# A change to a kernel

A Trainium2 kernel in raw Bass. Each change is traced through the code before it is run; then its result is given, and at the end why.

## The inputs

The reference program's inputs, by name, type and shape:

~~~text
x: float32 [32, 128, 128]
ctx_1024: float32 [32, 128, 128]
g_xattn: float32 [4]
g_ffn: float32 [4]
L0_xattn_Wq: float32 [128, 1024]
L0_xattn_bq: float32 [1024]
L0_xattn_Wk: float32 [128, 1024]
L0_xattn_bk: float32 [1024]
L0_xattn_Wv: float32 [128, 1024]
L0_xattn_bv: float32 [1024]
L0_xattn_Wo: float32 [1024, 128]
L0_xattn_bo: float32 [128]
L0_ffn_gate_w: float32 [8, 128]
L0_ffn_w1: float32 [8, 128, 128]
L0_ffn_b1: float32 [8, 128]
L0_ffn_w2: float32 [8, 128, 128]
L0_ffn_b2: float32 [8, 128]
L0_ffn_w3: float32 [8, 128, 128]
L0_ffn_b3: float32 [8, 128]
L0_ffn_sw1: float32 [256, 128]
L0_ffn_sw2: float32 [256, 128]
L0_ffn_sw3: float32 [128, 256]
L1_xattn_igate_kernel: float32 [384, 4]
L1_xattn_igate_bias: float32 [4]
L1_xattn_fgate_kernel: float32 [384, 4]
L1_xattn_fgate_bias: float32 [4]
L1_xattn_rms_scale: float32 [32]
L1_ffn_gate_w: float32 [8, 128]
L1_ffn_lb_bias: float32 [8]
L1_ffn_expert_gate_w: float32 [8, 64, 128]
L1_ffn_expert_up_w: float32 [8, 64, 128]
L1_ffn_expert_down_w: float32 [8, 128, 64]
L1_ffn_shared_gate_w: float32 [128, 128]
L1_ffn_shared_up_w: float32 [128, 128]
L1_ffn_shared_down_w: float32 [128, 128]
L2_xattn_ln_m_g: float32 [128]
L2_xattn_ln_m_b: float32 [128]
L2_xattn_ln_l_g: float32 [128]
L2_xattn_ln_l_b: float32 [128]
L2_xattn_Wq: float32 [128, 1024]
L2_xattn_Wkv: float32 [128, 2048]
L2_xattn_Wout: float32 [1024, 128]
L2_ffn_router_w: float32 [8, 128]
L2_ffn_router_b: float32 [8]
L2_ffn_fc1_w: float32 [8, 512, 128]
L2_ffn_fc1_b: float32 [8, 512]
L2_ffn_fc2_w: float32 [8, 128, 512]
L2_ffn_fc2_b: float32 [8, 128]
L2_ffn_layer_scale: float32 [8, 128]
L3_xattn_Wq: float32 [128, 128]
L3_xattn_Wk: float32 [128, 128]
L3_ffn_ln1_weight: float32 [128]
L3_ffn_ln1_bias: float32 [128]
L3_ffn_ln2_weight: float32 [128]
L3_ffn_ln2_bias: float32 [128]
L3_ffn_qkv_weight: float32 [192, 128]
L3_ffn_proj_weight: float32 [128, 128]
L3_ffn_router_weight: float32 [128, 8]
L3_ffn_moe_w1: float32 [8, 128, 256]
L3_ffn_moe_w2: float32 [8, 256, 128]
~~~

## The kernel

This version passes the check below. Parts that the changes do not touch are left out, as marked.

~~~python
from contextlib import ExitStack
import numpy as np
import concourse.bass as bass
from concourse import mybir
F32 = mybir.dt.float32
BF16 = mybir.dt.bfloat16
ALU = mybir.AluOpType
ACT = mybir.ActivationFunctionType
AX = mybir.AxisListType
ds = bass.ds
P = 128
NB = 32
D = 128
G4 = 4
NG = NB // G4
# ... lines 16 to 19 left out
    def __init__(self, eng, sem, base=0):
        self.eng, self.sem, self.base, self.n = eng, sem, base, 0
# ... lines 22 to 38 left out
class Space:
    def __init__(self, nc, ctx, name, k=None):
        self.nc, self.ctx, self.name = nc, ctx, name
# ... lines 42 to 46 left out
    def sb(self, name, shape, dt=F32):
        return self.ctx.enter_context(self.nc.sbuf_tensor(f"{self.name}_{name}", shape, dt))
    def ps(self, name, shape, dt=F32):
        return self.ctx.enter_context(self.nc.psum_tensor(f"{self.name}_{name}_ps", shape, dt))
    def sem(self, name):
        sem = self.sem_ctx.enter_context(self.nc.semaphore(f"{self.name}_{name}"))
        if self.sem_ctx is not self.ctx:
            self.stage.sems.append(sem)
        return sem
# ... lines 56 to 62 left out
    def _(sp):
        for sem in last:
            sp.sem_clear(sem)
# ... lines 66 to 76 left out
    def wait(self, eng):
        eng.wait_ge(self.arrived, 16 * len(self.loads))
class KeysAhead:
    def __init__(self, s, k, tiles, banks, slots):
        self.k, self.tiles, self.banks = k, tiles, banks
        self.kept = [s.sb(f"keys_kept{i}", [P, BANK]) for i in range(slots)]
        self.projected, self.taken = s.sem("keys_projected"), s.sem("keys_taken")
        self.stored = [s.sem(f"keys_stored{i}") for i in range(slots)]
    def project(self, pe, i):
        if i >= len(self.banks):
            pe.wait_ge(self.taken, i - len(self.banks) + 1)
        at = self.tiles[i] * P
# ... lines 89 to 137 left out
    f.norms = f.add(s.sb("l2_norms", [P, 4])[:, :], d["L2_norms"])
# ... lines 139 to 151 left out
    f.norms = f.add(s.sb("l3_norms", [P, 4])[:, :], d["L3_norms"])
# ... lines 153 to 158 left out
    f.rows = f.add(part(0, NB, D), d["ctx"].rearrange("b p d -> p b d"))
def row_moments(dve, link, k, some):
    late = k.late
    dif, mean, var, veps, veps2 = (t[:, some] for t in (late.dif, late.mean, late.var, late.veps, late.veps2))
    even_mean, even_m2, odd_mean, odd_m2 = (k.stats[:, some, i] for i in (1, 2, 4, 5))
# ... lines 164 to 177 left out
def normalise_twice(nc, k, name, gains, gain, shift):
    with ExitStack() as ctx:
        s = Space(nc, ctx, name, k)
        late = k.late
        mean, rstd, rstd2 = late.mean, late.rstd, late.rstd2
        halves = [slice(0, NB // 2), slice(NB // 2, NB)]
        kept_by_act = 4
        shift_by = s.sb("shift_by", [P, NB])
# ... lines 186 to 195 stand in the diff
                def make_shift(h):
                    dve.wait_ge(late.rstd_ready, 2 * h + 2)
                    dve.scalar_tensor_tensor(out=shift_by[:, halves[h]], in0=mean[:, halves[h]], scalar=-1.0,
                                             in1=rstd[:, halves[h]], op0=ALU.mult, op1=ALU.mult).then_inc(shift_ready, 1)
                link(dve.bn_stats(k.stats[:, NB - 1, :], k.x[:, NB - 1, :]))
                row_moments(dve, link, k, halves[1])
                make_shift(0)
                for g in range(NG):
# ... lines 204 to 207 left out
                    for j in range(G4):
                        t = g * G4 + j
                        dve.tensor_scalar(stage[g % 2][:, j, :], k.x[:, t, :], mean[:, t:t + 1], rstd2[:, t:t + 1],
                                          ALU.subtract, ALU.mult).then_inc(normed, 1)
# ... lines 212 to 218 stand in the diff
                    pe.wait_ge(normed, (g + 1) * G4)
                    if g >= BANKS:
                        pe.wait_ge(evacuated, g - BANKS + 1)
                    for j in range(G4):
                        ins = pe.transpose(turned_ps[g % BANKS][:, j * P:(j + 1) * P], stage[g % 2][:, j, :], k.ident[:, :])
                    ins.then_inc(turned, 1)
            @block.scalar
            def _(act):
                gains.wait(act)
                act.wait_ge(shift_ready, 1)
# ... lines 229 to 235 stand in the diff
                                   scale=gain, bias=shift).then_inc(evacuated, 1)
                keep_some(0)
                for g in range(NG):
                    if 1 <= g < kept_by_act:
                        keep_some(g)
                    take(g)
            @block.gpsimd
            def _(pool):
                row_powers(pool, k, halves[1], 2)
def normalise(nc, k, name, source="x", twice=False, gain=None, shift=None, gate_w=None, logits=None, arriving=None,
              fetch=(), gains=None, attended=None):
    with ExitStack() as ctx:
        s = Space(nc, ctx, name, k)
        raw = {"x": k.x, "rows": k.rows}[source]
        stats = s.sb("stats", [P, NB, 6])
        mean, var, dif, rstd, rstd2, veps, veps2, shift_by = (s.sb(n, [P, NB]) for n in (
# ... lines 252 to 254 left out
        scale = rstd2 if twice else rstd
        by_act = () if twice else (3,)
        kept_by_act = 5
# ... lines 258 to 264 left out
        (chain, veps_ready, rstd_ready, normed, act_normed, turned, evacuated, logit_mm, logit_out, stats_done,
         apart, mean_ready, shift_ready, rows_kept) = (s.sem(n) for n in (
             "chain", "veps_ready", "rstd_ready", "normed", "act_normed", "turned", "evacuated", "logit_mm", "logit_out",
             "stats_done", "apart", "mean_ready", "shift_ready", "rows_kept"))
        if attended is not None:
            joined, x_joined = s.sem("joined"), s.sem("x_joined")
# ... lines 271 to 273 left out
        with nc.Block() as block:
            zero_last_stage(block, k)
            @block.sync
            def _(sp):
                if arriving is not None:
                    for i, arrived in enumerate(arriving):
                        some = slice(i * NB // 4, (i + 1) * NB // 4)
                        sp.dma_start(k.x[:, some, :], k.d["x"][some].rearrange("b p d -> p b d")).then_inc(arrived, 16)
                    sp.dma_start(gates_raw[:, 0:4], k.d["g_xattn"].partition_broadcast(P)).then_inc(gates_in, 16)
                    sp.dma_start(gates_raw[:, 4:8], k.d["g_ffn"].partition_broadcast(P)).then_inc(gates_in, 16)
                    k.gates_fetch.start(sp)
                for f in fetch:
                    f.start(sp)
            @block.vector
            def _(dve):
                link = Chain(dve, chain)
                for h, half in enumerate(halves):
                    if attended is not None:
                        for g in range(half.start // G4, half.stop // G4):
                            tiles = slice(g * G4, g * G4 + G4)
                            dve.tensor_tensor(k.rows[:, tiles, :], k.rows[:, tiles, :], attended[:, tiles, :], ALU.add
                                              ).then_inc(joined, 1)
# ... lines 296 to 301 left out
                    even_mean, even_m2, odd_mean, odd_m2 = (stats[:, half, i] for i in (1, 2, 4, 5))
# ... lines 303 to 333 left out
                if attended is not None:
                    for g in range(NG):
                        tiles = slice(g * G4, g * G4 + G4)
# ... lines 337 to 345 left out
            def _(pe):
# ... lines 347 to 355 left out
                def route(g):
                    pe.wait_ge(evacuated, g + 1)
                    for t in range(g * G4, (g + 1) * G4):
                        at = t % (NB // 2)
                        ins = pe.matmul(logit_ps[t // (NB // 2)][:, at * E:(at + 1) * E], k.cols[:, t * P:(t + 1) * P],
                                        gate_w, start=True, stop=True)
# ... lines 362 to 373 left out
            def _(act):
                if gain is not None:
                    gains.wait(act)
# ... lines 377 to 379 left out
                def keep_some(g):
                    act.wait_ge(shift_ready, g // (NG // 2) + 1)
                    for t in range(g * G4, (g + 1) * G4):
                        act.activation(k.rows[:, t, :], raw[:, t, :], ACT.Identity, scale=rstd[:, t:t + 1],
                                       bias=shift_by[:, t:t + 1]).then_inc(rows_kept, 1)
                def norm_some(g):
                    act.wait_ge(shift_ready, g // (NG // 2) + 1)
                    if g >= 2:
                        act.wait_ge(turned, g - 1)
                    for j in by_act:
                        t = g * G4 + j
                        act.activation(stage[g % 2][:, j, :], raw[:, t, :], ACT.Identity, scale=scale[:, t:t + 1],
                                       bias=shift_by[:, t:t + 1]).then_inc(act_normed, 1)
                def take(g):
                    act.wait_ge(turned, g + 1)
                    place = k.cols[:, g * BANK:(g + 1) * BANK]
                    if gain is None:
                        act.activation(place, turned_ps[g % BANKS][:, :], ACT.Copy).then_inc(evacuated, 1)
                    else:
                        act.activation(place, turned_ps[g % BANKS][:, :], ACT.Identity, scale=gain, bias=shift
                                       ).then_inc(evacuated, 1)
# ... lines 401 to 408 left out
            def _(pool):
# ... lines 410 to 424 left out
                for h, half in enumerate(halves):
                    pool.wait_ge(veps_ready, h * powers + 1)
                    pool.tensor_tensor(rstd[:, half], veps[:, half], k.neg_half[:, half], ALU.pow).then_inc(rstd_ready, 1)
                    if twice:
                        pool.wait_ge(veps_ready, (h + 1) * powers)
# ... lines 430 to 436 stand in the diff
        s = Space(nc, ctx, name, k)
        mean, var, dif, scale, veps, shift_by = (s.sb(n, [P, NB]) for n in ("mean", "var", "dif", "scale", "veps", "shift_by"))
        parts = [slice(i, i + 2 * G4) for i in range(0, NB, 2 * G4)]
        by_act = (0, 3) if gain is None else (3,)
# ... lines 441 to 443 left out
        WARM = 0 if gate_w is None else 24
# ... lines 445 to 447 left out
        (chain, veps_ready, rstd_ready, scale_ready, normed, act_normed, turned, evacuated, logit_mm, logit_out) = (
            s.sem(n) for n in ("chain", "veps_ready", "rstd_ready", "scale_ready", "normed", "act_normed", "turned",
                               "evacuated", "logit_mm", "logit_out"))
        def normed_at(g):
            return k.rows[:, g * G4:(g + 1) * G4, :] if keep_rows else stage[g % 2][:, :, :]
        with nc.Block() as block:
            zero_last_stage(block, k)
            @block.sync
            def _(sp):
                for f in fetch:
                    f.start(sp)
# ... lines 459 to 465 stand in the diff
                link(dve.scalar_tensor_tensor(out=dif[:, :], in0=dif[:, :], scalar=0.25, in1=dif[:, :],
                                              op0=ALU.mult, op1=ALU.mult))
                link(dve.tensor_scalar(mean[:, :], mean[:, :], 0.5, None, ALU.mult))
# ... lines 469 to 475 left out
                for g in range(NG):
                    if g % 2 == 0:
                        some = parts[g // 2]
                        dve.wait_ge(rstd_ready, g // 2 + 1)
                        dve.scalar_tensor_tensor(out=shift_by[:, some], in0=mean[:, some], scalar=-1.0,
                                                 in1=scale[:, some], op0=ALU.mult, op1=ALU.mult).then_inc(scale_ready, 1)
                    if not keep_rows and g >= 2:
# ... lines 483 to 489 stand in the diff
                        dve.wait_ge(logit_mm, NG // 2 * (half + 1))
                        dve.tensor_copy(logits[:, half * NB // 2:(half + 1) * NB // 2, :],
# ... lines 492 to 494 left out
            def _(pe):
                def turn(g):
                    pe.wait_ge(normed, (g + 1) * len(by_dve))
                    pe.wait_ge(act_normed, (g + 1) * len(by_act))
                    if g >= BANKS:
                        pe.wait_ge(evacuated, g - BANKS + 1)
# ... lines 501 to 503 left out
                def route(g):
                    pe.wait_ge(evacuated, g + 1)
                    for t in range(g * G4, (g + 1) * G4):
                        at = t % (NB // 2)
                        ins = pe.matmul(logit_ps[t // (NB // 2)][:, at * E:(at + 1) * E], columns[:, t * P:(t + 1) * P],
                                        gate_w, start=True, stop=True)
# ... lines 510 to 513 left out
                for g in range(NG):
                    turn(g)
                    if gate_w is not None and g:
                        route(g - 1)
                if gate_w is not None:
# ... lines 519 to 525 stand in the diff
                    if not keep_rows and g >= 2:
# ... lines 527 to 533 stand in the diff
                    turned_cols = turned_ps[g % BANKS][:, :]
                    if tiled:
# ... lines 536 to 539 left out
                    if gain is None:
                        act.activation(place, turned_cols, ACT.Copy).then_inc(evacuated, 1)
                    else:
                        act.activation(place, turned_cols, ACT.Identity,
                                       scale=gain, bias=shift).then_inc(evacuated, 1)
# ... lines 545 to 551 left out
            def _(pool):
                pool.wait_ge(veps_ready, 1)
                for some in parts:
                    pool.tensor_tensor(scale[:, some], veps[:, some], k.neg_half[:, some], ALU.pow).then_inc(rstd_ready, 1)
def l0_attention(nc, k):
    H, DK = 16, 64
    C = H * DK // P
    SC = 1.0 / DK ** 0.5
    BODY, LAST_LAG = 2, 2
    LOOPS = (NB - 1 - LAST_LAG) // BODY
    with ExitStack() as ctx:
# ... lines 563 to 565 left out
        two = range(2)
# ... lines 567 to 587 left out
        def wait(eng, sem, q, per_tile, value):
            n = q * (BODY * per_tile) + value
            if not isinstance(q, int) or n >= 1:
                eng.wait_ge(sem, n)
        def schedule(eng, steps):
            def run(q, c):
                for step, behind in steps:
                    if not isinstance(q, int) or 0 <= q * BODY + c - behind < NB:
                        step(q, c - behind)
            for c in range(-1, LAST_LAG):
                run(0, c)
            with eng.Fori(0, LOOPS) as q:
                for c in range(LAST_LAG, LAST_LAG + BODY):
                    run(q, c)
            for c in range(LAST_LAG, NB + LAST_LAG - LOOPS * BODY):
                run(LOOPS, c)
# ... lines 604 to 608 left out
            def _(sp):
                def load(q, c):
                    wait(sp, v_mm, q, 2, 2 * (c - 1))
                    sp.dma_start(c_in[c % 2][:, :], k.d["ctxT"][ds(tile(q, c), 1), :, :].rearrange("o p d -> (o p) d")
                                 ).then_inc(c_loaded[c % 2], 16)
                schedule(sp, [(load, -1)])
# ... lines 615 to 750 left out
                def measure(q, c):
                    wait(dve, x_done, q, 1, c + 1)
                    dve.bn_stats(k.stats[:, ds(tile(q, c), 1), :].rearrange("p o s -> p (o s)"),
                                 k.x[:, ds(tile(q, c), 1), :].rearrange("p o d -> p (o d)")).then_inc(k.measured, 1)
# ... lines 755 to 774 left out
        rows = s.sb("rows", [E, NB * P])
        chain, shifted, exped, mask_ready, turned, taken = (s.sem(n) for n in (
            "chain", "shifted", "exped", "mask_ready", "turned", "taken"))
# ... lines 778 to 780 left out
            def _(sp):
                for half in range(2):
                    cols = slice(half * NB // 2 * P, (half + 1) * NB // 2 * P)
                    sp.wait_ge(taken, NG // 2 * (half + 1))
                    sp.dma_start(k.code_rows[:, cols], rows[:, cols]).then_inc(k.code_out, 16)
# ... lines 786 to 803 left out
            def _(act):
                act.wait_ge(shifted, 1)
                act.activation(p[:, :, :], p[:, :, :], ACT.Exp).then_inc(exped, 1)
            @block.tensor
            def _(pe):
                pe.wait_ge(mask_ready, 1)
                for g in range(NG):
                    for j in range(G4):
                        ins = pe.transpose(turned_ps[g][0:E, j * P:(j + 1) * P], mask[:, g * G4 + j, :], k.ident[:, :])
                    ins.then_inc(turned, 1)
# ... lines 814 to 822 left out
        two = range(2)
# ... lines 824 to 826 left out
        h_ps, x3_ps, x2_ps, y_ps = ([s.ps(f"{n}{i}", [P, BANK]) for i in two] for n in ("h", "x3", "x2", "y"))
# ... lines 828 to 838 left out
            def _(sp):
                sp.wait_ge(k.code_out, 32)
                for g in range(NG):
                    i = g % 2
                    if g >= 2:
                        sp.wait_ge(xs_ready, (g - 1) * E)
                        sp.wait_ge(masked, (g - 1) * E)
                    for n in range(E // QUART):
                        sp.dma_start(code[i][:, QUART * n:QUART * (n + 1), :],
                                     k.code_rows[QUART * n:QUART * (n + 1), g * BANK:(g + 1) * BANK].partition_broadcast(P)
                                     ).then_inc(code_in[i][n], 16)
# ... lines 850 to 984 left out
                def measure(g):
                    dve.wait_ge(y_used, g + 1)
                    for t in range(g * G4, (g + 1) * G4):
                        dve.bn_stats(k.stats[:, t, :], k.x[:, t, :]).then_inc(k.measured, 1)
# ... lines 989 to 1008 left out
def l1_gates(nc, k):
    NH = 4
    with ExitStack() as ctx:
# ... lines 1012 to 1014 left out
        bias = s.sb("bias", [2 * NH, 1])
# ... lines 1016 to 1019 left out
        ctx_rows, norms = k.ctx_v_w.rows, k.l2n_w.norms
        stats = s.sb("stats", [P, NB, 6])
        mean, dif, var, rstd = (s.sb(n, [P, NB]) for n in ("mean", "dif", "var", "rstd"))
        STAGES, HALF = 4, NB // 2
        normed = [s.sb(f"normed{i}", [P, G4, D]) for i in range(STAGES)]
# ... lines 1025 to 1027 left out
        (joined, loaded, gate_mm, gate_out, spread, chain, sized, softened, ready, turned, copied) = (
            s.sem(n) for n in ("joined", "loaded", "gate_mm", "gate_out", "spread", "chain", "sized", "softened", "ready",
                               "turned", "copied"))
# ... lines 1031 to 1033 left out
            def _(sp):
                sp.dma_start(w[:, :, :], k.d["L1_gates"]).then_inc(loaded, 16)
                sp.dma_start(bias[:, :], k.d["L1_gate_bias"]).then_inc(loaded, 16)
                sp.wait_ge(gate_out, NG)
                for dst, h0 in ((ig, 0), (fg, NH)):
                    for h in range(NH):
                        sp.dma_start(dst[h:P:NH, :],
                                     gates[h0 + h:h0 + h + 1, :].rearrange("o (b s) -> o b s", b=NB)
                                     ).then_inc(spread, 16)
                sp.wait_ge(ready, 1)
                sp.dma_start(k.neg_top, neg[:, :]).then_inc(k.neg_out, 16)
            @block.gpsimd
            def _(pool):
                pool.wait_ge(var_ready, 1)
                for i in range(2):
                    half = slice(HALF * i, HALF * i + HALF)
                    pool.tensor_tensor(rstd[:, half], var[:, half], k.neg_half[:, 0:HALF], ALU.pow).then_inc(rstd_ready, 1)
# ... lines 1051 to 1153 left out
def l1_attention(nc, k):
    NH, HD = 4, 32
    SC = HD ** -0.5
    PAIRS = NB // 2
    with ExitStack() as ctx:
        s = Space(nc, ctx, "l1a", k)
        two = range(2)
        v_all = s.sb("v_all", [P, NB, NH, HD + 1])
        RING = 4
        shift = [s.sb(f"shift{i}", [P, 2, NH * P]) for i in range(RING)]
# ... lines 1164 to 1372 left out
                def measure(b):
                    dve.wait_ge(x_done, b + 1)
                    for t in (2 * b, 2 * b + 1):
                        dve.bn_stats(k.stats[:, t, :], k.x[:, t, :]).then_inc(k.measured, 1)
# ... lines 1377 to 1397 left out
        rows = s.sb("rows", [E, NB * P])
# ... lines 1399 to 1407 left out
        chain, biased, squashed, mask_ready, part_ready, turned, summed, used, act_used = (s.sem(n) for n in (
            "chain", "biased", "squashed", "mask_ready", "part_ready", "turned", "summed", "used", "act_used"))
# ... lines 1410 to 1412 left out
            def _(sp):
                for half in range(2):
                    cols = slice(half * NB // 2 * P, (half + 1) * NB // 2 * P)
                    sp.wait_ge(used, NG // 4 * (half + 1))
                    sp.wait_ge(act_used, NG // 4 * (half + 1))
                    sp.dma_start(k.mask_code[:, cols], rows[:, cols]).then_inc(k.mask_out, 16)
            @block.scalar
            def _(act):
                act.wait_ge(biased, 1)
                act.activation(p[:, :, :], p[:, :, :], ACT.Sigmoid).then_inc(squashed, 1)
                for g in range(1, NG, 2):
                    act.wait_ge(turned, g + 1)
                    act.activation(rows[:, g * BANK:(g + 1) * BANK], turned_ps[g % TURNS][0:E, :], ACT.Copy).then_inc(act_used, 1)
                act.wait_ge(act_used, NG // 2)
# ... lines 1427 to 1468 left out
def l1_mixture(nc, k):
    PAIRS, NC, RING = E // 2, E // 2 + 1, 4
# ... lines 1471 to 1474 left out
        two = range(2)
        hidden = [s.sb(f"hidden{i}", [P, NC, BANK]) for i in two]
        chosen = [s.sb(f"chosen{i}", [P, BANK]) for i in range(RING)]
        gate = [s.sb(f"gate{i}", [P, BANK]) for i in range(3)]
        g_ps, u_ps, y_ps, keys_ps = ([s.ps(f"{n}{i}", [P, BANK]) for i in two] for n in ("g", "u", "y", "keys"))
        keys = KeysAhead(s, k, range(NB), keys_ps, 4)
        stats, mean_var, veps, rstd = (s.sb(n, [P, G4, w]) for n, w in (("stats", 6), ("mean_var", 2), ("veps", 1), ("rstd", 1)))
        normed = s.sb("normed", [P, G4, D])
        gain, shift = k.l2n_w.norms[:, 2:3], k.l2n_w.norms[:, 3:4]
        x_measured, moments, veps_ready, rstd_ready, rows_ready, turned, cols_ready = (s.sem(n) for n in (
            "x_measured", "moments", "veps_ready", "rstd_ready", "rows_ready", "turned", "cols_ready"))
# ... lines 1486 to 1644 left out
def l2_attention(nc, k):
    H, DK, KV = 16, 64, 2 * P
# ... lines 1647 to 1649 left out
    BODY, FIRST, LAST_LAG = 2, 4, 2
    LOOPS = (ROUNDS - 1 - FIRST) // BODY
    TILE = 1 / BODY
    two = range(2)
    with ExitStack() as ctx:
# ... lines 1655 to 1673 left out
        def wait(eng, sem, q, per_round, value, most=None):
            n = q * int(BODY * per_round) + value
            if isinstance(q, int) and most is not None:
                n = min(n, most)
            if not isinstance(q, int) or n >= 1:
                eng.wait_ge(sem, n)
        def schedule(eng, steps):
            def run(q, c):
                for step, behind in steps:
                    if not isinstance(q, int) or 0 <= q * BODY + c - behind < ROUNDS:
                        step(q, c - behind)
            for c in range(-2, FIRST):
                run(0, c)
            with eng.Fori(0, LOOPS) as q:
                for c in range(FIRST, FIRST + BODY):
                    run(q, c)
            for c in range(FIRST, ROUNDS + LAST_LAG - LOOPS * BODY):
                run(LOOPS, c)
# ... lines 1692 to 1699 left out
        with nc.Block() as block:
            zero_last_stage(block, k)
            @block.sync
            def _(sp):
                def load(q, c, part, slot, loaded):
                    sp.dma_start(slot, k.kv_ahead[ds(q * BODY + c, 1), part, :, :].rearrange("o p n -> (o p) n")
                                 ).then_inc(loaded, 16)
                def load_keys(q, c):
                    wait(sp, s_mm, q, 4, 4 * (c - 1))
                    load(q, c, 0, kT[c % 2][:, 0, :, :].rearrange("p i s -> p (i s)"), k_loaded[c % 2])
                def load_values(q, c):
                    wait(sp, av_mm, q, 1, c - 1)
                    load(q, c, 1, v[c % 2][:, 0, :, :].rearrange("p h d -> p (h d)"), v_loaded[c % 2])
                schedule(sp, [(load_keys, -2), (load_values, 0)])
            @block.gpsimd
            def _(pool):
                def scale(q, c, a):
                    wait(pool, inv_ready, q, 2, 2 * c + a + 1)
                    p = probs[c % 2][a]
                    pool.tensor_tensor(p[:, :, :], p[:, :, :],
                                       per_row(inv[c % 2][a][:, :, :].rearrange("p i o -> p (i o)"), KV), ALU.mult
                                       ).then_inc(scaled, 1)
                def place_tile(q, c):
                    if c % 2 == 0:
                        wait(pool, v_mm, q, 2, 2 * c)
                        pool.tensor_copy(own_t[:, :], own_of(q, c)).then_inc(t_ready, 1)
                schedule(pool, [(place_tile, 1), (part(scale, 0), 0), (part(scale, 1), 0)])
# ... lines 1727 to 1813 left out
            def _(act):
                def exps(a, odd):
                    def run(q, c):
                        wait(act, nm_ready, q, 4, 4 * c + 2 * a + odd + 1)
                        wait(act, p_mm, q, 4, 4 * (c - 2) + 2 * (a + 1))
                        for i in two:
                            act.activation(probs[c % 2][a][:, 2 * i + odd, :], s_ps[a][odd][:, i * KV:(i + 1) * KV], ACT.Exp,
                                           bias=nm[c % 2][a][:, i, odd:odd + 1],
# ... lines 1822 to 1841 left out
            def _(dve):
# ... lines 1843 to 1873 left out
                def measure(q, c):
                    if c % 2:
                        wait(dve, x_done, q, 1, c + 1)
                        dve.bn_stats(k.stats[:, ds(tile(q, c), 1), :].rearrange("p o s -> p (o s)"),
                                     k.x[:, ds(tile(q, c), 1), :].rearrange("p o d -> p (o d)")).then_inc(k.measured, 1)
# ... lines 1879 to 1881 left out
def last_mixture(nc, k, name, gate, capacity, w):
    with ExitStack() as ctx:
# ... lines 1884 to 1895 left out
        o_ps = [s.ps(f"o{i}", [P, BANK]) for i in range(OB)]
        prefix_ps, total_ps = s.ps("prefix", [P, BANK]), s.ps("total", [P, BANK])
# ... lines 1898 to 1903 stand in the diff
            def _(sp):
                for g in range(NG):
                    tiles = slice(g * G4, (g + 1) * G4)
                    sp.wait_ge(added, G4 * E * (g + 1))
                    sp.dma_start(k.out[tiles].rearrange("b p d -> p b d"), k.x[:, tiles, :]).then_inc(stored, 16)
                sp.wait_ge(stored, 16 * NG)
                for f in k.fetches:
                    if f.started:
                        f.wait(sp)
            @block.gpsimd
            def _(pool):
                pool.memset(carry[:, :, :], 1.0).then_inc(filled, 1)
                pool.wait_ge(filled, 1)
                pool.memset(carry[:, :, 0:1], 0.0).then_inc(filled, 1)
# ... lines 1918 to 1972 left out
            def _(dve):
                link = Chain(dve, chain)
                link(dve.tensor_reduce(red[:, :], k.logits[:, :, :], AX.X, ALU.max))
                dve.tensor_tensor(p[:, :, :], k.logits[:, :, :], per_row(red[:, :], E), ALU.subtract).then_inc(shifted, 1)
# ... lines 1977 to 1998 left out
                link(dve.tensor_tensor(until[:, :, :], until[:, :, :], total[:, :, :], ALU.subtract))
                link(dve.tensor_tensor(place[:, :, :], by_expert(prefix_ps), until[:, :, :], ALU.add))
                link(dve.tensor_scalar(place[:, :, :], place[:, :, :], float(capacity), gate, ALU.is_le, ALU.mult))
# ... lines 2002 to 2011 stand in the diff
                                                 scalar=k.weight[:, ds(g * G4 + j, 1), u:u + 1].rearrange("p o e -> p (o e)"),
# ... lines 2013 to 2018 left out
def l3_attention(nc, k):
# ... lines 2020 to 2022 left out
    BODY = 4
    LAST_LAG = 3
    AHEAD = 4
    FIRST = BODY
    LOOPS = (NB - AHEAD - FIRST) // BODY
    GT = 2
# ... lines 2029 to 2033 left out
    with ExitStack() as ctx:
# ... lines 2035 to 2038 left out
        two = range(2)
# ... lines 2040 to 2060 left out
        stats = s.sb("stats", [P, GT, 6])
        dif, both, spread, mean, rstd, shift = (s.sb(n, [P, GT]) for n in (
            "dif", "both", "spread", "mean", "rstd", "shift"))
        normed = s.sb("normed", [P, GT, D])
# ... lines 2065 to 2090 left out
        (chain, carry_made, shifted, exped, queue_ready, counted, routed) = (s.sem(n) for n in (
            "chain", "carry_made", "shifted", "exped", "queue_ready", "counted", "routed"))
# ... lines 2093 to 2098 left out
        def wait(eng, sem, q, per_element, value):
            n = q * int(BODY * per_element) + value
            if not isinstance(q, int) or n >= 1:
                eng.wait_ge(sem, n)
        def schedule(eng, steps, loops=LOOPS, first=-AHEAD, draining=None):
# ... lines 2104 to 2136 left out
        with nc.Block() as block:
# ... lines 2138 to 2146 left out
                    sp.dma_start(v_raw[i][:, :], k.d["ctx"][ds(tile(q, c), 1), :, :].rearrange("o p d -> (o p) d")
                                 ).then_inc(v_loaded[i], 16)
# ... lines 2149 to 2509 left out
            def _(dve):
# ... lines 2511 to 2578 left out
                def divide(q, c):
# ... lines 2580 to 2585 left out
                def measure(q, g):
                    wait(dve, x_added, q, ADDS, ADDS * GT * (g + 1))
                    wait(dve, norm_step, q, NORM_STEPS * GROUP, NORM_STEPS * g)
                    for j in range(GT):
                        xt = k.x[:, ds(first_tile(q, g) + j, 1), :].rearrange("p o d -> p (o d)")
                        dve.bn_stats(stats[:, j, :], xt).then_inc(measured, 1)
# ... lines 2592 to 2611 left out
                def measure_rows(q, c):
                    early = 12
                    tiles = range(early, NB - 1) if c == NB - 1 else range(early)
                    for t in tiles:
                        dve.wait_ge(x_done, t + 1)
                        dve.bn_stats(k.stats[:, t, :], k.x[:, t, :]).then_inc(k.late.measured, 1)
                        if t == NB // 2 - 1:
                            dve.wait_ge(k.late.measured, NB // 2)
                            row_moments(dve, link, k, slice(0, NB // 2))
                schedule(dve, [(divide, 3), (for_part(cutoffs, 0), 0), (for_part(cutoffs, 1), 0),
                               (in_group(measure, 1), 1 - AHEAD)], loops=0,
                         draining=[(divide_last, 3), (negate_last, 1), (mask_last, 2), (measure_rows, 2)])
def l3_block_attention(nc, k):
# ... lines 2625 to 2630 stand in the diff
        wq, wk, wv, proj, head_of = w.wq, w.wk, w.wv, w.proj, w.head_of
        two = range(2)
        stage = [s.sb(f"stage{i}", [P, PJ, S]) for i in two]
        stage4 = [s.sb(f"stage4{i}", [P, PJ, R, S]) for i in two]
        qT, kT = [s.sb(f"qT{i}", [P, P]) for i in two], [s.sb(f"kT{i}", [P, R, P]) for i in two]
        WV = R * HD + R
        v = [s.sb(f"v{i}", [P, PJ, GK, WV]) for i in range(4)]
        own_head = s.sb("own_head", [P, R])
        own_cols = s.sb("own_cols", [P, PJ, P])
        causal = s.sb("causal", [P, GK, P])
        score = [s.sb(f"score{i}", [P, H, S]) for i in two]
        mx = [s.sb(f"mx{i}", [P, H]) for i in two]
# ... lines 2643 to 2649 stand in the diff
        o_ps = out_ps[:, 0:GK * WV].rearrange("p (g w) -> p g w", g=GK)
# ... lines 2651 to 2657 stand in the diff
             "s_out", "maxed", "shifted", "exped", "inv_ready", "p_mm", "p_ready", "o_mm", "ao_ready",
             "aoT_mm", "aoT_ready", "y_mm", "y_ready"))
        NN = P // PJ
        def wait(eng, sem, q, per_n, value):
            n = q * (BODY * per_n) + value
            if not isinstance(q, int) or n >= 1:
                eng.wait_ge(sem, n)
        def schedule(eng, steps, between=None):
# ... lines 2666 to 2673 left out
            if between is not None:
                between()
            for c in range(BODY, 2 * BODY):
                for step, behind in steps:
                    if c - behind < BODY:
                        step(NN // BODY - 1, c - behind)
        def first_position(q, c):
            return ((q * BODY + c) % NN) * PJ
        with nc.Block() as block:
# ... lines 2683 to 2705 stand in the diff
                pool.memset(causal[:, :, :], 0.0).then_inc(filled, 1)
                pool.wait_ge(filled, 2)
                pool.affine_select(out=own_head[:, :], in_=own_head[:, :], compare_op=ALU.is_ge, fill=0.0,
                                   base=0, pattern=[[-S, R]], channel_multiplier=1).then_inc(made, 1)
                pool.wait_ge(made, 1)
                pool.affine_select(out=own_head[:, :], in_=own_head[:, :], compare_op=ALU.is_ge, fill=0.0,
                                   base=S - 1, pattern=[[S, R]], channel_multiplier=-1).then_inc(made, 1)
                pool.wait_ge(made, 2)
                pool.tensor_copy(own_cols[:, :, :].rearrange("p j (g r d) -> p (j g) r d", g=GK, r=R),
                                 own_head[:, :].unsqueeze(1).unsqueeze(3).to_broadcast([P, PJ * GK, R, HD])
                                 ).then_inc(made, 1)
                for j in range(PJ):
                    pool.wait_ge(made, 3 + j)
                    part = causal[S * j:S * j + S, :, :].rearrange("p g (r t) -> p (g r) t", r=R)
                    pool.affine_select(out=part, in_=part, compare_op=ALU.is_ge, fill=-3e38,
                                       base=0, pattern=[[0, H], [-1, S]], channel_multiplier=1).then_inc(made, 1)
                pool.wait_ge(made, 3 + PJ)
# ... lines 2723 to 2725 left out
                def gather(q, c):
                    wait(pool, v_mm, q, 1, c - 1)
                    src = k.cols[:, :].rearrange("p (s t) -> p t s", s=S)[:, ds(first_position(q, c), PJ), :]
# ... lines 2729 to 2731 left out
                    pool.tensor_copy(stage4[c % 2][:, :, :, :],
                                     stage[c % 2][:, :, :].unsqueeze(2).to_broadcast([P, PJ, R, S])).then_inc(staged, 1)
                def shift(q, c):
                    t = score[c % 2]
# ... lines 2736 to 2742 stand in the diff
                def project(q, c):
                    tokens = stage[c % 2][:, :, :].rearrange("p j s -> p (j s)")
# ... lines 2745 to 2756 left out
                def scores(q, c):
# ... lines 2758 to 2760 left out
                    wait(pe, y_ready, q, 1, c - 2)
                    wait_apart(pe, k.waited_pe)
                    for j in range(PJ):
                        for g in range(GK):
                            rows = slice(32 * g, 32 * g + 32)
# ... lines 2766 to 2787 left out
                def output(q, c):
                    wait(pe, aoT_ready, q, 1, c + 1)
                    wait(pe, y_ready, q, 1, c)
                    wait(pe, s_out, q, 1, min(c + 3, NN - BODY * q) if isinstance(q, int) else c + 3)
                    wait_apart(pe, k.waited_pe)
                    pe.matmul(y_ps, aoT[:, :], proj[:, :], start=True, stop=True).then_inc(y_mm, 1)
                schedule(pe, [(scores, 0), (project, -1), (turn_out, 2), (turn_probs, 1), (values, -1), (output, 2), (apply, 1)])
            @block.scalar
            def _(act):
# ... lines 2797 to 2799 left out
                def take_p(q, c):
                    wait(act, p_mm, q, 1, c + 1)
                    wait(act, o_mm, q, 1, c)
                    act.activation(pT[:, :, :], p_ps[:, :].rearrange("p (g s) -> p g s", g=GK), ACT.Copy
                                   ).then_inc(p_ready, 1)
                def take_turned(q, c):
                    wait(act, aoT_mm, q, 1, c + 1)
                    wait(act, y_mm, q, 1, c)
# ... lines 2808 to 2815 stand in the diff
                    act.activation(qT[c % 2][:, :], q_ps, ACT.Copy).then_inc(q_ready, 1)
                schedule(act, [(take_q, -1), (take_turned, 2), (take_p, 1), (take_out, 2), (exps, 0)])
            @block.vector
            def _(dve):
                dve.wait_ge(made, 3 + PJ + 4)
                w.wait(dve)
                def take_k(q, c):
# ... lines 2823 to 2826 left out
                def take_v(q, c):
# ... lines 2828 to 2832 left out
                def soften(q, c):
# ... lines 2834 to 2840 left out
                def divide(q, c):
                    wait(dve, o_mm, q, 1, c + 1)
                    dve.reciprocal(inv[:, :, :], o_ps[:, :, R * HD:WV]).then_inc(inv_ready, 1)
                    wait(dve, inv_ready, q, 1, c + 1)
                    wait(dve, aoT_mm, q, 1, c)
# ... lines 2846 to 2852 stand in the diff
        k = Shared()
        k.fetches = []
# ... lines 2855 to 2857 left out
        k.rows = s.sb("rows", [P, NB, D])
# ... lines 2859 to 2863 left out
        k.gates_w = s.sb("gates_w", [P, 4, E])
        k.logits, k.weight = (s.sb(n, [P, NB, E]) for n in ("logits", "weight"))
        k.stats = k.logits[:, :, 0:6]
# ... lines 2867 to 2878 left out
        k.late.dif, k.late.mean, k.late.var, k.late.veps, k.late.veps2, k.late.rstd, k.late.rstd2 = (
            s.sb(f"late_{n}", [P, NB]) for n in ("dif", "mean", "var", "veps", "veps2", "rstd", "rstd2"))
# ... lines 2881 to 2900 left out
def l1_cross(nc, k):
    with ExitStack() as ctx:
        k.ctx_normed = Space(nc, ctx, "l1").sb("ctx_normed", [P, NB, P])
        l1_gates(nc, k)
        l1_attention(nc, k)
def l2_cross(nc, k):
    l2_attention(nc, k)
# ... lines 2908 to 2919 stand in the diff
    a = {n: np.asarray(v) for n, v in inputs.items()}
    a["ctx"] = a.pop("ctx_1024")
# ... lines 2922 to 2979 left out
~~~

## The check

Each version is built for the chip and then run in the instruction-level simulator with its race detector on. The run must end, and the outputs must be finite and agree with the reference within bounds. A version can fail by a data race, a semaphore race, a deadlock, NaN or inf, wrong values, a read of memory that it has not written, or a refusal by the build. The simulator fills memory that was never written with NaN and refuses most reads of bytes that still belong to an earlier tile.

## Change 1, to the kernel above

~~~diff
--- before.py
+++ after.py
@@ -186,10 +186,20 @@
         stage = [s.sb(f"stage{i}", [P, G4, D]) for i in range(2)]
         BANKS = 4
         turned_ps = [s.ps(f"turned{i}", [P, BANK]) for i in range(BANKS)]
-        (chain, normed, turned, evacuated, shift_ready, rows_kept) = (s.sem(n) for n in (
-            "chain", "normed", "turned", "evacuated", "shift_ready", "rows_kept"))
+        (chain, normed, turned, evacuated, shift_ready, kept_act, kept_dve) = (s.sem(n) for n in (
+            "chain", "normed", "turned", "evacuated", "shift_ready", "kept_act", "kept_dve"))
         with nc.Block() as block:
             zero_last_stage(block, k)
+            @block.sync
+            def _(sp):
+                for g in range(NG):
+                    tiles = slice(g * G4, (g + 1) * G4)
+                    if g < kept_by_act:
+                        sp.wait_ge(kept_act, G4 * (g + 1))
+                    else:
+                        sp.wait_ge(kept_dve, G4 * (g - kept_by_act + 1))
+                    sp.dma_start(k.residual_rows[tiles].rearrange("b p d -> p b d"), k.rows[:, tiles, :]
+                                 ).then_inc(k.residual_out, 16)
             @block.vector
             def _(dve):
                 link = Chain(dve, chain)
@@ -212,7 +222,7 @@
                 dve.wait_ge(late.rstd_ready, 4)
                 for t in range(kept_by_act * G4, NB):
                     dve.tensor_scalar(k.rows[:, t, :], k.x[:, t, :], mean[:, t:t + 1], rstd[:, t:t + 1],
-                                      ALU.subtract, ALU.mult).then_inc(rows_kept, 1)
+                                      ALU.subtract, ALU.mult).then_inc(kept_dve, 1)
             @block.tensor
             def _(pe):
                 for g in range(NG):
@@ -229,7 +239,7 @@
                 def keep_some(g):
                     for t in range(g * G4, (g + 1) * G4):
                         act.activation(k.rows[:, t, :], k.x[:, t, :], ACT.Identity, scale=rstd[:, t:t + 1],
-                                       bias=shift_by[:, t:t + 1]).then_inc(rows_kept, 1)
+                                       bias=shift_by[:, t:t + 1]).then_inc(kept_act, 1)
                 def take(g):
                     act.wait_ge(turned, g + 1)
                     act.activation(k.cols[:, g * BANK:(g + 1) * BANK], turned_ps[g % BANKS][:, :], ACT.Identity,
@@ -430,7 +440,9 @@
                         pool.tensor_tensor(rstd2[:, half], veps2[:, half], k.neg_half[:, half], ALU.pow
                                            ).then_inc(rstd_ready, 1)
 def normalise_measured(nc, k, name, twice=False, gain=None, shift=None, keep_rows=False, gate_w=None, columns=None,
-                       logits=None, fetch=(), gains=None):
+                       logits=None, fetch=(), gains=None, raw=None, stats=None):
+    raw = k.x if raw is None else raw
+    stats = k.stats if stats is None else stats
     tiled = columns is not None
     columns = columns if tiled else k.cols
     with ExitStack() as ctx:
@@ -459,7 +471,7 @@
             @block.vector
             def _(dve):
                 link = Chain(dve, chain)
-                even_mean, even_m2, odd_mean, odd_m2 = (k.stats[:, :, i] for i in (1, 2, 4, 5))
+                even_mean, even_m2, odd_mean, odd_m2 = (stats[:, :, i] for i in (1, 2, 4, 5))
                 link(dve.tensor_tensor(dif[:, :], even_mean, odd_mean, ALU.subtract))
                 link(dve.tensor_tensor(var[:, :], even_m2, odd_m2, ALU.add))
                 link(dve.tensor_tensor(mean[:, :], even_mean, odd_mean, ALU.add))
@@ -483,7 +495,7 @@
                         dve.wait_ge(turned, g - 1)
                     for j in by_dve:
                         t = g * G4 + j
-                        dve.tensor_scalar(normed_at(g)[:, j, :], k.x[:, t, :], mean[:, t:t + 1], scale[:, t:t + 1],
+                        dve.tensor_scalar(normed_at(g)[:, j, :], raw[:, t, :], mean[:, t:t + 1], scale[:, t:t + 1],
                                           ALU.subtract, ALU.mult).then_inc(normed, 1)
                 if gate_w is not None:
                     for half in range(2):
@@ -519,7 +531,7 @@
                     route(NG - 1)
             @block.scalar
             def _(act):
-                if gain is not None:
+                if gains is not None:
                     gains.wait(act)
                 def norm_some(g):
                     act.wait_ge(scale_ready, g // 2 + 1)
@@ -527,7 +539,7 @@
                         act.wait_ge(turned, g - 1)
                     for j in by_act:
                         t = g * G4 + j
-                        act.activation(normed_at(g)[:, j, :], k.x[:, t, :], ACT.Identity, scale=scale[:, t:t + 1],
+                        act.activation(normed_at(g)[:, j, :], raw[:, t, :], ACT.Identity, scale=scale[:, t:t + 1],
                                        bias=shift_by[:, t:t + 1]).then_inc(act_normed, 1)
                 def take(g):
                     act.wait_ge(turned, g + 1)
@@ -1898,6 +1910,7 @@
         (chain, filled, shifted, exped, queue_ready, counted, h_mm, act_done, o_mm, added, stored) = (s.sem(n) for n in (
             "chain", "filled", "shifted", "exped", "queue_ready", "counted", "h_mm", "act_done", "o_mm", "added",
             "stored"))
+        joined = s.sem("joined")
         with nc.Block() as block:
             zero_last_stage(block, k)
             @block.sync
@@ -2002,10 +2015,18 @@
                 link(dve.tensor_tensor(k.weight[:, :, :], place[:, :, :].rearrange("p e t -> p t e"), rest[:, :, :],
                                        ALU.mult))
                 w.wait(dve)
+                def join(g):
+                    tiles = ds(g * G4, G4)
+                    dve.scalar_tensor_tensor(out=k.x[:, tiles, :], in0=k.attended[:, tiles, 0:D], scalar=gate,
+                                             in1=k.x[:, tiles, :], op0=ALU.mult, op1=ALU.add).then_inc(joined, 1)
                 def add(g, u):
+                    if u == 0:
+                        join(g)
                     dve.wait_ge(o_mm, g * E + u + 1)
                     if u or not isinstance(g, int) or g:
                         dve.wait_ge(added, (g * E + u) * G4)
+                    if u == 0:
+                        dve.wait_ge(joined, g + 1)
                     for j in range(G4):
                         xt = k.x[:, ds(g * G4 + j, 1), :].rearrange("p o d -> p (o d)")
                         dve.scalar_tensor_tensor(out=xt, in0=o_ps[u % OB][:, j * D:(j + 1) * D],
@@ -2625,6 +2646,7 @@
     H, GK, R, HD, S, PJ = 16, 4, 4, 8, NB, 4
     SC = HD ** -0.5
     BODY = 4
+    RW, TAIL = D + 6, 3
     with ExitStack() as ctx:
         s = Space(nc, ctx, "l3b", k)
         w = k.l3b_w
@@ -2643,7 +2665,8 @@
         inv = s.sb("inv", [P, GK, R])
         pT = s.sb("pT", [P, GK, P])
         ao, aoT = s.sb("ao", [P, H, HD]), s.sb("aoT", [P, P])
-        y = [s.sb(f"y{i}", [P, D]) for i in two]
+        y = [s.sb(f"y{i}", [P, RW]) for i in range(4)]
+        residual = s.sb("residual", [P, P // PJ, D])
         s_ps = s.ps("s", [P, GK, BANK])
         qk_ps, v_ps, p_ps, out_ps = (s.ps(n, [P, BANK]) for n in ("qk", "v", "p", "out"))
         q_ps, k_ps = (qk_ps[:, i * P:(i + 1) * P] for i in range(2))
@@ -2651,7 +2674,8 @@
         aoT_ps = out_ps[:, GK * WV:GK * WV + P]
         y_ps = s_ps[:, 0, P:2 * P]
         att_in = s.sem("att_in")
-        y_stored = [s.sem(f"y_stored{i}") for i in two]
+        y_stored = [s.sem(f"y_stored{i}") for i in range(4)]
+        residual_in, y_joined, y_measured = (s.sem(n) for n in ("residual_in", "y_joined", "y_measured"))
         (filled, made, staged, k_mm, v_mm, q_ready, k_ready, v_ready, s_mm, s_out, maxed, shifted, exped,
          inv_ready, p_mm, p_ready, o_mm, ao_ready, aoT_mm, aoT_ready, y_mm, y_ready) = (s.sem(n) for n in (
              "filled", "made", "staged", "k_mm", "v_mm", "q_ready", "k_ready", "v_ready", "s_mm",
@@ -2683,23 +2707,32 @@
             zero_last_stage(block, k)
             @block.sync
             def _(sp):
+                sp.wait_ge(k.residual_out, 16 * NG)
+                for j in range(PJ):
+                    sp.dma_start(residual[S * j:S * j + S, :, :],
+                                 k.residual_rows[:, :, :].rearrange("s (c j) d -> s j c d", j=PJ)[:, j, :, :]
+                                 ).then_inc(residual_in, 16)
                 def store(q, c):
-                    wait(sp, y_ready, q, 1, c + 1)
+                    wait(sp, y_measured, q, 1, c + 1)
+                    if isinstance(q, int) and q * BODY + c >= NN - TAIL:
+                        for j in range(PJ):
+                            at = first_position(q, c) + j
+                            sp.dma_start(k.attended[at:at + 1, :, :], y[c % 4][S * j:S * j + S, :]
+                                         ).then_inc(att_in, 16)
+                        return
                     dst = k.block_out[:, ds(first_position(q, c), PJ), :].rearrange("s j d -> j s d")
-                    sp.dma_start(dst, y[c % 2][:, :]).then_inc(y_stored[c % 2], 16)
+                    sp.dma_start(dst, y[c % 4][:, :]).then_inc(y_stored[c % 4], 16)
                 def stored(n):
-                    for i in two:
-                        sp.wait_ge(y_stored[i], 16 * n // 2)
+                    for i in range(4):
+                        sp.wait_ge(y_stored[i], 16 * ((n + 3 - i) // 4))
                 def take_back(first, last):
                     sp.dma_start(k.attended[first * PJ:last * PJ, :, :],
                                  k.block_out[:, first * PJ:last * PJ, :].rearrange("s t d -> t s d")).then_inc(att_in, 16)
                 def take_most():
-                    stored(NN - BODY)
-                    take_back(0, NN - BODY)
-                schedule(sp, [(store, 2)], take_most)
-                stored(NN)
-                take_back(NN - BODY, NN)
-                sp.wait_ge(att_in, 32)
+                    stored(NN - TAIL)
+                    take_back(0, NN - TAIL)
+                schedule(sp, [(store, 3)], take_most)
+                sp.wait_ge(att_in, 16 + 16 * PJ * TAIL)
             @block.gpsimd
             def _(pool):
                 pool.memset(own_head[:, :], 1.0).then_inc(filled, 1)
@@ -2736,7 +2769,13 @@
                     wait(pool, maxed, q, 1, c + 1)
                     pool.tensor_tensor(t[:, :, :], t[:, :, :], per_row(mx[c % 2][:, :], S), ALU.subtract
                                        ).then_inc(shifted, 1)
-                schedule(pool, [(gather, -2), (shift, 0)])
+                def join(q, c):
+                    if isinstance(q, int) and q * BODY + c == 0:
+                        pool.wait_ge(residual_in, 16 * PJ)
+                    wait(pool, y_ready, q, 1, c + 1)
+                    rows = residual[:, ds(q * BODY + c, 1), :].rearrange("p o d -> p (o d)")
+                    pool.tensor_tensor(y[c % 4][:, 0:D], y[c % 4][:, 0:D], rows, ALU.add).then_inc(y_joined, 1)
+                schedule(pool, [(gather, -2), (join, 3), (shift, 0)])
             @block.tensor
             def _(pe):
                 w.wait(pe)
@@ -2808,8 +2847,8 @@
                     act.activation(aoT[:, :], aoT_ps, ACT.Copy).then_inc(aoT_ready, 1)
                 def take_out(q, c):
                     wait(act, y_mm, q, 1, c + 1)
-                    wait(act, y_stored[c % 2], q, 8, 16 * (c // 2))
-                    act.activation(y[c % 2][:, :], y_ps, ACT.Copy).then_inc(y_ready, 1)
+                    wait(act, y_stored[c % 4], q, 4, 16 * (c // 4))
+                    act.activation(y[c % 4][:, 0:D], y_ps, ACT.Copy).then_inc(y_ready, 1)
                 def take_q(q, c):
                     wait(act, k_mm, q, 1, c + 1)
                     wait(act, s_mm, q, 1, c - 1)
@@ -2846,7 +2885,10 @@
                     dve.tensor_tensor(ao[:, :, :].rearrange("p (g r) d -> p g r d", g=GK),
                                       o_ps[:, :, 0:R * HD].rearrange("p g (r d) -> p g r d", r=R),
                                       inv[:, :, :].unsqueeze(3).to_broadcast([P, GK, R, HD]), ALU.mult).then_inc(ao_ready, 1)
-                schedule(dve, [(soften, 0), (take_k, -1), (take_v, -1), (divide, 1)])
+                def measure(q, c):
+                    wait(dve, y_joined, q, 1, c + 1)
+                    dve.bn_stats(y[c % 4][:, D:RW], y[c % 4][:, 0:D]).then_inc(y_measured, 1)
+                schedule(dve, [(soften, 0), (take_k, -1), (take_v, -1), (measure, 3), (divide, 1)])
 def program(nc, d, out, first=0, last=99):
     with ExitStack() as ctx:
         s = Space(nc, ctx, "net")
@@ -2908,12 +2950,15 @@
 def l3_block(nc, k):
     with ExitStack() as ctx:
         norms = k.l3b_w.norms
-        k.block_out = nc.dram_tensor("block_out", (NB, P, D), F32, kind="Internal").ap()
-        k.attended = Space(nc, ctx, "l3").sb("attended", [P, NB, D])
+        k.block_out = nc.dram_tensor("block_out", (NB, P, D + 6), F32, kind="Internal").ap()
+        k.residual_rows = nc.dram_tensor("residual_rows", (NB, P, D), F32, kind="Internal").ap()
+        l3 = Space(nc, ctx, "l3")
+        k.attended = l3.sb("attended", [P, NB, D + 6])
+        k.residual_out = l3.sem("residual_out")
         normalise_twice(nc, k, "n3f", k.l3b_w, norms[:, 0:1], norms[:, 1:2])
         l3_block_attention(nc, k)
-        normalise(nc, k, "n3m", attended=k.attended, gains=k.l3b_w, source="rows", gain=norms[:, 2:3], shift=norms[:, 3:4],
-                  gate_w=k.gates_w[:, 3, :], logits=k.logits)
+        normalise_measured(nc, k, "n3m", gains=k.l3b_w, gain=norms[:, 2:3], shift=norms[:, 3:4],
+                           gate_w=k.gates_w[:, 3, :], logits=k.logits, raw=k.attended[:, :, 0:D], stats=k.attended[:, :, D:D + 6])
         last_mixture(nc, k, "l3f", k.tg[:, 7:8], -(-NB * P * 2 * 5 // (E * 4)), k.l3f_w)
 def layouts(inputs):
     import numpy as np
~~~

### Trace

1. Hunks in order.
 - `normalise_twice`: `rows_kept` splits into `kept_act` and `kept_dve`. A new sync program stores `k.rows` to DRAM `k.residual_rows` on `k.residual_out`.
 - `normalise_measured`: `raw` and `stats` arguments; the guard becomes `if gains is not None`.
 - `last_mixture`: semaphore `joined`, and `join(g)` updating `k.x` from `k.attended[..., 0:D]`.
 - `l3_block_attention`: `RW` = 134, `TAIL` = 3, four `y` slots of [P, 134], `residual` [P, 32, 128], four `y_stored`, new `residual_in`, `y_joined`, `y_measured`; store lag 3; direct tail copies; pool `join`; DVE `measure`; `take_out` uses slot c % 4.
 - `l3_block`: wider `block_out` and `attended`, new DRAM tensor and semaphore, and `normalise_measured` replaces `normalise`.

2. Row stores. ACT keeps groups 0 to 3, 16 increments of `kept_act`. DVE keeps tiles 16 to 31, 16 of `kept_dve`. For g=0 the wait is `kept_act` 4, g=3 waits 16, g=4 waits `kept_dve` 4, g=7 waits 16. Each semaphore has one in-order incrementing engine, so the count names the right tiles. The split matters: a shared counter would have mixed them. Eight DMAs give `residual_out` 128, and the only wait is `16 * NG` = 128, the full total, so no partial completions are trusted.

3. Could `k.rows` be overwritten while a store is in flight at the block's end? The next block's sync program first waits for 128, and its printed engines touch `k.cols`, not `k.rows`. `normalise_measured` with `keep_rows=False` does not write rows either. Closed.

4. Residual layout. `residual_rows[s, t, d]` comes from `k.rows[t, s, d]`. The load `"s (c j) d -> s j c d"` at j puts position 4c+j of sequence s at `residual[32j+s, c, :]`. The `y` rows of step n hold 32j+s at position 4n+j, as the store `"s j d -> j s d"` shows. `join` reads index n. Shapes are [32, 32, 128] on both sides. Four loads give `residual_in` 64 = `16 * PJ`. The layouts match.

5. Is that wait executed? It sits under `isinstance(q, int) and q * BODY + c == 0`. The first lines of `schedule` are left out. The printed drain runs q=7 with c from 4 to 7, which fits a prologue with q=0 and c up to 3, then a loop with c from 4 to 7 and q from 0 to 6; the `% NN` in `first_position` also fits (gather reaches 24+9=33). Join lag 3 then has n=0 at prologue c=3 with an integer q. In the loop join receives c 1 to 4, so n runs 1 to 28. In the drain it receives 1, 2, 3 with q=7: n = 29, 30, 31. All 32 are visited once.

6. Slots. `take_out` waits `y_stored[c % 4]` for 16q + 16(c // 4). At n=2 that is 0 (first use). At n=6 (q=1, c=2) it is 16: store 2 has landed. At n=31 (q=7, c=3) it is 112: stores 3, 7, ..., 27, seven of them. All are ordinary stores, below 29, so the tail's switch to `att_in` starves nobody. Slot reuse by join and measure follows, since join waits `y_ready` n+1, measure waits `y_joined` n+1, and store waits `y_measured` n+1. The bytes D:134 written by `bn_stats` are covered by the same chain.

7. Tail. The loop stores 0 to 28, then `between` calls `stored(29)`: (32, 31, 30, 29) // 4 = 8, 7, 7, 7. Slot 0 holds n = 0, 4, ..., 28, which is eight; the others seven. Correct. `take_back(0, 29)` fills partitions 0 to 115. Tail copies for n = 29, 30, 31 fill partitions 116 to 127, one partition per j, from 32 partitions of 134 values: 4288 elements each side. The shape [1, 32, 134] against [32, 134] differs in rank, but `dst[h:P:NH, :]` in `l1_gates` is fed the same kind of pair in reverse, and each is one legal partition dim plus a run. Total on `att_in`: 16 + 12·16 = 208 = `16 + 16 * PJ * TAIL`. Only the full total is waited.

8. Does the new order on pool and DVE make a cycle? Pool step c: gather(c+2), join(c-3), shift(c). join(c-3) needs ACT's `take_out(c-3)`, at ACT step c-1 before exps(c-1). That needs PE `output(c-3)` at PE step c-1, which waits `s_out` c, that is DVE soften(c-1), at DVE step c-1. It also needs ao from divide(c-3), at DVE step c-2. PE step c-1 turns probabilities of c-2, needing shift(c-2), at pool step c-2. None reaches pool step c.

9. DVE step c: soften(c), take_k(c+1), take_v(c+1), measure(c-3), divide(c-1). measure waits on join(c-3). Pool reaches it after gather(c+2), which waits `v_mm` c+1, i.e. the values issued at PE step c-1 ahead of output. shift(c) waits `maxed` from soften(c), already ahead of measure. In the drain measure(29) precedes divide(31); `take_out(29)` is at ACT step 31, needing nothing of divide(31). `take_out(n)` also needs store n-4, whose measure is four steps earlier. The printed waits contain no cycle.

10. Engines: pool adds SBUF to SBUF, within its own partitions, so the cores need no order between them. `bn_stats` reads 128 and writes 6 disjoint values. `block_out` rows are 134 wide, matching `y` and `attended`, so mean and m2 at 1, 2, 4, 5 travel with their row.

11. `normalise_measured`: `raw` and `stats` are slices of `attended`, complete before the block starts by the wait for 208. Gain is set here, and `gains=k.l3b_w` was already waited in n3f. Earlier callers with a gain had to supply gains, so the guard loses no wait. `k.logits` is written late and the old alias `k.stats` is not read here, so that aliasing is gone.

12. `last_mixture`: `join(g)` writes four tiles, then add(g, 0) waits `joined` g+1 before touching them; at g=0 it is 1, at g=7 it is 8. Only `join` increments it. The output store waits `added` 4E(g+1), after those adds. The value added is gate · (attention + kept rows). Is that the old sum? The old update of x (in lines 337 to 345) is left out; the expert weights carry the same `gate`, which is consistent with x + gate · (rows + mixture).

13. Semaphore `residual_out` comes from a Space without `k`, so it is not in the stage's clear list; it is used once and reaches 128. How the allocator recycles names is left out. SBUF grows in the attention stage by 16384 + 768 + 1120 = 18272 bytes per partition. The total cannot be formed.

14. The riskiest access is the four-slot `y` with its tail route; it closes on `wait(act, y_stored[c % 4], q, 4, 16 * (c // 4))` and the 208 wait. Remaining doubt is space, the unseen old gate of the join and the recycled semaphore. The forecast is a pass.

Verdict before the run: it passes the check (chance of passing: 84 in 100).

### Result

The version passed the check. It also gave the right result on a Trainium2 chip.

## Why change 1 passed

A near version deadlocked:

~~~text
DeadlockException: Deadlock detected!
simulate(): machine quiescent with 5 timeline(s) still parked — deadlock:
  The program has branches, so an instruction said to be still to come may never run.
  Core 0: SP is stuck at I-22434 (UnconditionalBranch, just after kernel.py:2720): l3b_att_in (Sem134) is 208 and must be >= 272. Everything found on this core that adds to it has run; SP I-21372 (DMACopy, kernel.py:2720) is the last in program order.
[cut]
~~~

From that version to this one:

~~~diff
--- before.py
+++ after.py
@@ -2647,5 +2647,5 @@
     SC = HD ** -0.5
     BODY = 4
-    RW = D + 6
+    RW, TAIL = D + 6, 3
     with ExitStack() as ctx:
         s = Space(nc, ctx, "l3b", k)
@@ -2715,5 +2715,5 @@
                 def store(q, c):
                     wait(sp, y_measured, q, 1, c + 1)
-                    if isinstance(q, int) and q * BODY + c >= NN - BODY:
+                    if isinstance(q, int) and q * BODY + c >= NN - TAIL:
                         for j in range(PJ):
                             at = first_position(q, c) + j
@@ -2725,13 +2725,13 @@
                 def stored(n):
                     for i in range(4):
-                        sp.wait_ge(y_stored[i], 16 * n // 4)
+                        sp.wait_ge(y_stored[i], 16 * ((n + 3 - i) // 4))
                 def take_back(first, last):
                     sp.dma_start(k.attended[first * PJ:last * PJ, :, :],
                                  k.block_out[:, first * PJ:last * PJ, :].rearrange("s t d -> t s d")).then_inc(att_in, 16)
                 def take_most():
-                    stored(NN - BODY)
-                    take_back(0, NN - BODY)
+                    stored(NN - TAIL)
+                    take_back(0, NN - TAIL)
                 schedule(sp, [(store, 3)], take_most)
-                sp.wait_ge(att_in, 16 + 16 * PJ * BODY)
+                sp.wait_ge(att_in, 16 + 16 * PJ * TAIL)
             @block.gpsimd
             def _(pool):
~~~

The riskiest place is where the output rows split between two routes. `store` takes the direct route only under `isinstance(q, int)`. With lag 3, the loop passes `c - behind` = 1 to 4, so steps 1 to 28 run with a symbolic `q` and go to `k.block_out`. Only steps 29, 30 and 31 reach `store` from the drain with q = 7.

`TAIL = 3` matches that: `stored(29)` waits for 8, 7, 7 and 7 stores, `take_back(0, 29)` loads positions 0 to 115, and twelve direct copies fill 116 to 127. The total is 16 + 16·4·3 = 208.

The near version used `BODY` = 4 as the tail. Its final wait was 16 + 16·4·4 = 272, but step 28 had taken the ordinary route, so `att_in` stopped at 208. The message prints exactly these values: "is 208 and must be >= 272". Its `take_back(0, 28)` also left step 28's four positions unloaded; the deadlock hid that. Moving the `store` threshold alone changes no step, because 28 never arrives there as an integer.

The rule comes from the code: the tail length must equal the number of steps the drain runs with an integer `q`. The skill's DMA page adds that only the full count proves all data landed. The run on the chip gave the right result too.

The trace in hindsight. The forecast was right. Steps 5 and 7 decided it: drain steps 29, 30, 31, store counts 8, 7, 7, 7, and 208 on `att_in`.

Step 9 is false where it says "whose measure is four steps earlier". `measure(n-4)` runs at schedule step n-1 and `take_out(n)` at step n+2, so it is three steps earlier; the conclusion stands. Step 7's "The loop stores 0 to 28" is loose: by step 5, store 0 runs in the prologue and the loop runs 1 to 28; the counts stand.

The loop and prologue in step 5 were inferred past left-out lines; the 208 in the message agrees with a three-step drain. Step 12's old gate, step 13's semaphore clearing and SBUF total, and part of step 8 also rested on left-out lines. The pass settles space and the values for this check, not how semaphores are recycled in general.

To carry over. When the last steps of a software-pipelined schedule take another route chosen by `isinstance(q, int)`, count how many steps at that lag the drain really runs, and check that the bulk transfer's range and the final semaphore total both use that count.
